# A change to a kernel

A Trainium2 kernel in Tile. Each change is traced through the code before it is run; then its result is given, and at the end why.

## The inputs

From the reference program:

~~~python
kernel_name = 'mk_conv_seq_d2_conv_nchw128_3ca195'
~~~

The reference program's inputs, by name, type and shape:

~~~text
x: float32 [32, 128, 56, 56]
L0_conv_dw_kernel: float32 [128, 1, 7, 7]
L0_conv_dw_bias: float32 [128]
L0_conv_ln_gamma: float32 [128]
L0_conv_ln_beta: float32 [128]
L0_conv_Wg: float32 [128, 8]
L0_conv_bg: float32 [8]
L0_conv_W1: float32 [8, 128, 512]
L0_conv_b1: float32 [8, 512]
L0_conv_W2: float32 [8, 512, 128]
L0_conv_b2: float32 [8, 128]
L0_conv_layer_scale: float32 [128, 1, 1]
L1_conv_w1: float32 [8, 128]
L1_conv_b1: float32 [8]
L1_conv_g1: float32 [8]
L1_conv_be1: float32 [8]
L1_conv_m1: float32 [8]
L1_conv_v1: float32 [8]
L1_conv_wh: float32 [128, 8]
L1_conv_bh: float32 [128]
L1_conv_ww: float32 [128, 8]
L1_conv_bw: float32 [128]
L1_conv_wc: float32 [128, 128, 3, 3]
L1_conv_bc: float32 [128]
L1_conv_g2: float32 [128]
L1_conv_be2: float32 [128]
L1_conv_m2: float32 [128]
L1_conv_v2: float32 [128]
~~~

## The kernel

This version passes the check below. Parts that the changes do not touch are left out, as marked.

~~~python
from contextlib import ExitStack
import concourse.bass as bass
import concourse.tile as tile
from concourse import mybir
from concourse.masks import make_identity
from concourse._compat import with_exitstack
F32 = mybir.dt.float32
I32 = mybir.dt.int32
U16 = mybir.dt.uint16
F16 = mybir.dt.float16
AF = mybir.ActivationFunctionType
ALU = mybir.AluOpType
AX = mybir.AxisListType
PSUM = bass.MemoryType.PSUM
DRAM = bass.MemoryType.DRAM
N, C, H, W = 32, 128, 56, 56
HW = H * W
T = N * HW
E = 8
CAP = int(1.25 * T / E)
FF = 4 * C
P = 128
NT = T // P
NPAIR = N // 2
TPP = 2 * HW // P
ST = -(-CAP // P)
BLK = 4
CH = 2
RW = C + E + 1
KB = 8
VB = 2
WIN = 2 * H - 1
def bc(ap, shape):
    return ap.to_broadcast(shape)
@with_exitstack
def moe_conv_then_coordatt_kernel(ctx: ExitStack, tc: tile.TileContext, a: dict, out: bass.AP):
    nc = tc.nc
    def after(ins, other):
        tc.add_manual_dep(ins, other.name, mybir.DependencyInfo(mybir.DependencyClass.Sync, mybir.DependencyReason.DATA),
                          reason="the rows that all experts write")
    dram = ctx.enter_context(tc.tile_pool(name="dram", bufs=1, space=DRAM))
    y_d = dram.tile([N, C, HW], F32, name="y_d")
    xn_d = dram.tile([T + P, RW], F32, name="xn_d")
    acc_d = dram.tile([2 * T + E * ST * P, RW], F32, name="acc_d")
    const = ctx.enter_context(tc.tile_pool(name="const", bufs=1))
    def load(name, shape, src, eng=None):
        t = const.tile(list(shape), F32, name=name)
        (eng or nc.sync).dma_start(t, src)
        return t
    ident = const.tile([P, P], F32, name="ident")
    make_identity(nc, ident)
    zeros = const.tile([P, RW], F32, name="zeros")
    nc.gpsimd.memset(zeros, 0.0)
    none = const.tile([P, 1], F32, name="none")
    nc.gpsimd.memset(none, -1.0)
    nc.scalar.dma_start(xn_d[T : T + P, 0 : RW - 1], zeros[:, 0 : RW - 1])
    nc.scalar.dma_start(xn_d[T : T + P, RW - 1 : RW], none)
    gamma_c = load("gamma_c", [C, 1], a["ln_gamma"])
    beta_c = load("beta_c", [C, 1], a["ln_beta"])
    gamma_bc = load("gamma_bc", [P, C], a["ln_gamma"].rearrange("c x -> x c").partition_broadcast(P))
    beta_bc = load("beta_bc", [P, C], a["ln_beta"].rearrange("c x -> x c").partition_broadcast(P))
    wg = load("wg", [C, E], a["Wg"])
    bg_bc = load("bg_bc", [P, E], a["bg"].partition_broadcast(P))
    proj = const.tile([C, C + E], F32, name="proj")
    nc.vector.tensor_scalar(proj[:, 0:C], ident, -1.0 / C, None, ALU.add)
    logit_c = const.tile([P, E], F32, name="logit_c")
    with tc.tile_pool(name="setup", bufs=1) as sp, tc.tile_pool(name="setup_ps", bufs=1, space=PSUM) as spp:
        wgg = sp.tile([C, E], F32, name="wgg")
        nc.vector.tensor_scalar(wgg, wg, gamma_c, None, ALU.mult)
        pw = spp.tile([C, E], F32, name="pw")
        nc.tensor.matmul(pw, lhsT=proj[:, 0:C], rhs=wgg, start=True, stop=True)
        nc.vector.tensor_copy(proj[:, C : C + E], pw)
        beta_w = sp.tile([C, P], F32, name="beta_w")
        nc.vector.tensor_copy(beta_w, bc(beta_c, [C, P]))
        pb = spp.tile([P, E], F32, name="pb")
        nc.tensor.matmul(pb, lhsT=beta_w, rhs=wg, start=True, stop=True)
        nc.vector.tensor_tensor(logit_c, pb, bg_bc, ALU.add)
    with ExitStack() as st:
        cp1 = st.enter_context(tc.tile_pool(name="dwc", bufs=1))
        xp = st.enter_context(tc.tile_pool(name="dwx", bufs=3))
        wp = st.enter_context(tc.tile_pool(name="dww", bufs=3))
        yp = st.enter_context(tc.tile_pool(name="dwy", bufs=3))
        pp = st.enter_context(tc.tile_pool(name="dwp", bufs=8, space=PSUM))
        G = P // 2
        z49 = cp1.tile([P, TPP, RW], F32, name="z49")
        nc.gpsimd.memset(z49, 0.0)
        dwb = cp1.tile([P, C], F32, name="dwb")
# ... lines 88 to 90 left out
        NB = 4
        NI = N // NB
        bands = [cp1.tile([P, 7, G], F32, name=f"band_{k}") for k in range(3)]
        for t in bands:
            nc.gpsimd.memset(t, 0.0)
        for cp in range(C // 2):
            hk = wp.tile([P, 7, H], F32, tag="hk", name=f"hk{cp}")
            xt = xp.tile([P, N, W], F32, tag="xt", name=f"xt{cp}")
# ... lines 99 to 105 left out
            yt = yp.tile([P, 2, N // 2, W], F32, tag="yt", name=f"yt{cp}")
            for b in range(NB // 2):
                acc = [pp.tile([P, NI, W], F32, tag="acc", name=f"acc{cp}_{b}_{c}") for c in range(2)]
# ... lines 109 to 122 left out
                for c in range(2):
                    ch = c * (C // 2) + cp
                    dst = yt[:, c, b * NI : (b + 1) * NI, :]
                    if c == 0:
                        nc.scalar.activation(dst, acc[c], AF.Identity, bias=dwb[:, ch : ch + 1])
                    else:
                        nc.vector.tensor_scalar(dst, acc[c], dwb[:, ch : ch + 1], None, ALU.add)
            for half in range(2):
                for c in range(2):
# ... lines 132 to 139 left out
    prp = pr_stack.enter_context(tc.tile_pool(name="prp", bufs=1))
    prio = prp.tile([P, E, NT], F32, name="prio")
    with ExitStack() as st:
        yp = st.enter_context(tc.tile_pool(name="lny", bufs=2))
        cp1 = st.enter_context(tc.tile_pool(name="lnc", bufs=2))
        xp = st.enter_context(tc.tile_pool(name="lnx", bufs=4))
        sp = st.enter_context(tc.tile_pool(name="lns", bufs=3))
        pp = st.enter_context(tc.tile_pool(name="lnp", bufs=8, space=PSUM))
        halves = ((0, TPP // 2), (TPP // 2, TPP))
        U = TPP - TPP // 2
        rank_e = sp.tile([P, E], F32, name="rank_e", bufs=1)
        for e in range(E):
            nc.gpsimd.memset(rank_e[:, e : e + 1], float(E - e))
        one_u = sp.tile([P, U], F32, name="one_u", bufs=1)
        nc.gpsimd.memset(one_u, 1.0)
        all_e = sp.tile([P, U], F32, name="all_e", bufs=1)
        nc.gpsimd.memset(all_e, float(E))
        yts = {}
        class Unit:
            def __init__(self, i, h):
                self.i, self.h = i, h
                self.j0, self.j1 = halves[h]
                self.n = self.j1 - self.j0
                self.nm = f"{i}_{h}"
            def tile(self, pool, tag, shape=None):
                t = pool.tile(shape or [P, U], F32, tag=tag, name=f"{tag}{self.nm}")
                return t[:, 0 : self.n]
            def over_tokens(self, x):
                return bc(x.unsqueeze(1), [P, self.n, E])
            def over_experts(self, x):
                return bc(x.unsqueeze(2), [P, self.n, E])
            def over_channels(self, x):
                return bc(x.unsqueeze(2), [P, self.n, C])
            def centre(self):
                if self.h == 0:
                    for i in range(len(yts), min(self.i + 2, NPAIR)):
                        yt = yp.tile([C, 2, HW], F32, tag="yt", name=f"lnyt{i}")
                        nc.sync.dma_start(yt, y_d[2 * i : 2 * i + 2].rearrange("n c f -> c n f"))
                        yts[i] = yt.rearrange("c n f -> c (n f)").rearrange("c (p j) -> c j p", j=TPP)
                yf = yts[self.i]
                self.cen = self.tile(cp1, "cen", [P, U, C + E])
                self.var = self.tile(sp, "var")
                for g in range(0, self.n, 3):
                    m = min(3, self.n - g)
                    ps = pp.tile([P, 3, C + E], F32, tag="ps", name=f"lnps{self.nm}_{g}")
                    for j in range(m):
                        nc.tensor.matmul(ps[:, j, :], lhsT=yf[:, self.j0 + g + j, :], rhs=proj, start=True, stop=True)
                    nc.scalar.copy(self.cen[:, g : g + m, :], ps[:, 0:m, :])
                    for j in range(g, g + m):
                        sq = sp.tile([P, C], F32, tag="sq", name=f"sq{self.nm}_{j}")
                        nc.scalar.activation(sq, self.cen[:, j, 0:C], AF.Square, accum_out=self.var[:, j : j + 1])
            def spread(self):
                self.rstd = self.tile(sp, "rstd")
                nc.gpsimd.tensor_scalar(self.var, self.var, 1.0 / C, 1e-6, ALU.mult, ALU.add)
                nc.gpsimd.tensor_tensor(self.rstd, self.var, bc(mhalf, [P, self.n]), ALU.pow)
            def normalise(self):
                n = self.n
                self.row = self.tile(xp, "xn", [P, U, RW])
                xn = self.row[:, :, 0:C]
                rstd = self.rstd
                nc.vector.tensor_tensor(xn, self.cen[:, :, 0:C], self.over_channels(rstd), ALU.mult)
                l = self.tile(sp, "lgs", [P, U, E])
                nc.vector.tensor_tensor(l, self.cen[:, :, C : C + E], self.over_experts(rstd), ALU.mult)
                nc.vector.tensor_tensor(xn, xn, bc(gamma_bc.unsqueeze(1), [P, n, C]), ALU.mult)
                nc.gpsimd.tensor_tensor(xn, xn, bc(beta_bc.unsqueeze(1), [P, n, C]), ALU.add)
                nc.vector.tensor_tensor(l, l, self.over_tokens(logit_c), ALU.add)
                t = self.tile(sp, "gt", [P, U, E])
                self.oh = [self.tile(sp, f"oh{k}", [P, U, E]) for k in range(2)]
                self.m = [self.tile(sp, f"m{k}") for k in range(2)]
                self.first, second = self.tile(sp, "first"), self.tile(sp, "second")
                for k in range(2):
                    nc.vector.tensor_reduce(self.m[k], l, AX.X, ALU.max)
                    nc.vector.tensor_tensor(t, l, self.over_experts(self.m[k]), ALU.is_equal)
                    nc.vector.tensor_tensor(t, t, self.over_tokens(rank_e), ALU.mult)
                    mx = (self.first, second)[k]
                    nc.vector.tensor_reduce(mx, t, AX.X, ALU.max)
                    nc.vector.tensor_tensor(self.oh[k], self.over_tokens(rank_e), self.over_experts(mx), ALU.is_equal)
                    if k == 0:
                        nc.vector.scalar_tensor_tensor(l, self.oh[0], -3.0e38, l, ALU.mult, ALU.add)
                nc.vector.tensor_tensor(self.m[1], self.m[1], self.m[0], ALU.subtract)
            def exp(self):
                nc.scalar.activation(self.m[1], self.m[1], AF.Exp)
            def gates(self):
                n, mx, w0, w1 = self.n, self.m[1], self.tile(sp, "w0"), self.tile(sp, "w1")
                one = one_u[:, 0:n]
                t = self.tile(sp, "gt2", [P, U, E])
# ... lines 226 to 242 left out
        mhalf = sp.tile([P, 1], F32, name="mhalf", bufs=1)
# ... lines 244 to 256 left out
    with ExitStack() as st:
        rc = st.enter_context(tc.tile_pool(name="rc", bufs=1))
        rp = st.enter_context(tc.tile_pool(name="rt", bufs=1))
        sp = st.enter_context(tc.tile_pool(name="rts", bufs=2))
        rpp = st.enter_context(tc.tile_pool(name="rtp", bufs=2, space=PSUM))
        ones = rc.tile([P, P], F32, name="ones")
        nc.gpsimd.memset(ones, 1.0)
        ones_h = rc.tile([P, P], F16, name="ones_h")
        nc.gpsimd.memset(ones_h, 1.0)
        ones_t = rc.tile([P, NT], F16, name="ones_t")
        nc.gpsimd.memset(ones_t, 1.0)
        before = rc.tile([P, P], F32, name="before")
        nc.gpsimd.affine_select(out=before, in_=ones, compare_op=ALU.is_gt, fill=0.0,
                                base=0, pattern=[[1, P]], channel_multiplier=-1)
        before_h = rc.tile([P, P], F16, name="before_h")
        nc.vector.tensor_copy(before_h, before)
        behind_h = rc.tile([P, P], F16, name="behind_h")
# ... lines 274 to 276 left out
        ii = rc.tile([P, ST], I32, name="ii")
        iota_h = rc.tile([P, ST], F32, name="iota_h")
        nc.gpsimd.iota(ii, pattern=[[1, ST]], base=0, channel_multiplier=0)
        nc.vector.tensor_copy(iota_h, ii)
        kk = rc.tile([P, KB], I32, name="kk")
        iota_k = rc.tile([P, KB], F32, name="iota_k")
        nc.gpsimd.iota(kk, pattern=[[1, KB]], base=0, channel_multiplier=0)
        nc.vector.tensor_copy(iota_k, kk)
        pk = rc.tile([P, KB], F32, name="pk")
        nc.gpsimd.iota(kk, pattern=[[P, KB]], base=0, channel_multiplier=1)
        nc.vector.tensor_copy(pk, kk)
        pcol = pk[:, 0:1]
        spare = rc.tile([P, ST], F32, name="spare")
        nc.vector.tensor_scalar(spare, iota_h, float(P), float(T), ALU.mult, ALU.add)
        nc.vector.tensor_scalar(spare, spare, pcol, None, ALU.add)
        first = rc.tile([P, 1], F32, name="first")
        nc.vector.tensor_copy(first, spare[:, 0:1])
        beyond = rc.tile([P, ST], F32, name="beyond")
        shift = rc.tile([P, 1], F32, name="shift")
        nc.vector.tensor_scalar(shift, pcol, -float(P), None, ALU.add)
        thr = rc.tile([P, E], F32, name="thr")
        nc.vector.memset(thr, 0.5)
        room = rc.tile([P, E], F32, name="room")
        junk = rp.tile([P, NT], F32, name="junk")
        def search(experts):
            cols = slice(experts[0], experts[-1] + 1)
            n = len(experts)
            nm = f"{experts[0]}"
            def counts(op, scalars, name):
                cnt = sp.tile([P, n], F32, tag=f"cnt{n}", name=f"cnt{nm}_{name}")
                for k, e in enumerate(experts):
                    nc.vector.tensor_scalar(junk, prio[:, e, :], scalars[:, k : k + 1], None, op, ALU.add,
                                            accum_out=cnt[:, k : k + 1])
                    if k % 2 and k < n - 1:
                        yield
                tot = rpp.tile([P, n], F32, tag="r", name=f"tot{nm}_{name}")
                nc.tensor.matmul(tot, lhsT=ones, rhs=cnt, start=True, stop=True)
                return tot
            for b in range(1, 25):
                mid = sp.tile([P, n], F32, tag=f"mid{n}", name=f"mid{nm}_{b}")
# ... lines 317 to 319 left out
                enough = sp.tile([P, n], F32, tag=f"enough{n}", name=f"enough{nm}_{b}")
# ... lines 321 to 326 left out
        def route(e, idx):
            nm = f"_{e}"
            tl = lambda n, shape, dt: rp.tile(list(shape), dt, tag=n, name=n + nm)
# ... lines 330 to 335 left out
            ps = rpp.tile([P, NPAIR], F32, tag="r", name=f"pre{nm}")
# ... lines 337 to 341 left out
            yield
            keep = tl("keep", [P, NT], F16)
            nc.vector.scalar_tensor_tensor(keep, nth, room[:, e : e + 1], eq, ALU.is_le, ALU.mult)
            yield
            nc.vector.scalar_tensor_tensor(keep, prio[:, e, :], thr[:, e : e + 1], keep, ALU.is_gt, ALU.add)
            yield
            gone = tl("gone", [P, NT], F16)
            nc.vector.tensor_tensor_scan(gone, ones_t, keep, 0.0, ALU.add, ALU.subtract)
            n = tl("n", [P, 1], F16)
            nc.vector.tensor_scalar(n, gone[:, NT - 1 : NT], -1.0, float(NT), ALU.mult, ALU.add)
            base = rpp.tile([P, 2], F32, tag="r", name=f"base{nm}")
            nc.tensor.matmul(base[:, 0:1], lhsT=before_h, rhs=n, start=True, stop=True)
            nc.tensor.matmul(base[:, 1:2], lhsT=ones_h, rhs=n, start=True, stop=True)
            yield
            bi = tl("bi", [P, 1], I32)
            nc.vector.tensor_copy(bi, base[:, 0:1])
            nc.vector.tensor_copy(idx[2], base[0:1, 1:2])
            lo = tl("lo", [P, 1], I32)
            nc.vector.tensor_scalar(lo, bi, P - 1, None, ALU.bitwise_and)
            nc.vector.tensor_scalar(bi, bi, 7, None, ALU.logical_shift_right)
            room_l = tl("room_l", [P, 1], F32)
            nc.vector.tensor_scalar(room_l, lo, -1.0, float(P), ALU.mult, ALU.add)
            h0 = tl("h0", [P, 1], F32)
            nc.vector.tensor_copy(h0, bi)
            yield
            v = tl("v", [P, KB * P], U16)
            nc.vector.memset(v[:, 0:P], 0)
            nc.vector.memset(v[:, P + NT : KB * P], 0)
            nc.vector.scalar_tensor_tensor(v[:, P : P + NT], gone, room_l, keep, ALU.add, ALU.mult)
            yield
            bit = tl("bit", [P, P + NT], U16)
            W_ = P + NT
            for b in range(10):
# ... lines 375 to 392 left out
            ps = rpp.tile([P, 2, ST], F32, tag="r", name=f"ids{nm}")
# ... lines 394 to 408 left out
            nc.vector.tensor_tensor(q, q, a, ALU.subtract)
            nc.vector.tensor_scalar(q, q, shift, None, ALU.add)
            nc.vector.tensor_scalar(pair, q, -float(TPP // 2), 1.0 / TPP, ALU.add, ALU.mult)
            nc.vector.tensor_scalar(pair, pair, float(3 << 22), -float(3 << 22), ALU.add, ALU.add)
            nc.vector.scalar_tensor_tensor(q, pair, float(TPP * (P - 1)), q, ALU.mult, ALU.add)
            yield
            nc.vector.scalar_tensor_tensor(a, a, float(TPP), q, ALU.mult, ALU.add)
            nc.vector.tensor_tensor(a, a, spare, ALU.subtract)
            nc.vector.scalar_tensor_tensor(a, ps[:, 0, :], 0.0, a, ALU.is_gt, ALU.mult)
            nc.vector.tensor_tensor(a, a, spare, ALU.add)
            yield
            nc.vector.tensor_scalar(idx[0], a, first, None, ALU.min)
            nc.vector.tensor_scalar(beyond, a, float(T), float(e * ST * P), ALU.is_ge, ALU.mult)
            nc.vector.scalar_tensor_tensor(idx[1], a, float(T), beyond, ALU.add, ALU.add)
            yield
        cp1 = st.enter_context(tc.tile_pool(name="fc", bufs=1))
        wp = st.enter_context(tc.tile_pool(name="fw", bufs=2))
        xp = st.enter_context(tc.tile_pool(name="fx", bufs=7))
        tp = st.enter_context(tc.tile_pool(name="ft", bufs=2))
        hp = st.enter_context(tc.tile_pool(name="fh", bufs=2))
        op = st.enter_context(tc.tile_pool(name="fo", bufs=4))
        xsp = st.enter_context(tc.tile_pool(name="fs", bufs=2))
        ptp = st.enter_context(tc.tile_pool(name="fpt", bufs=1, space=PSUM))
        php = st.enter_context(tc.tile_pool(name="fph", bufs=3, space=PSUM))
        pyp = st.enter_context(tc.tile_pool(name="fpy", bufs=2, space=PSUM))
        NF = FF // P
        ls_bc = cp1.tile([P, C], F32, name="ls_bc")
        nc.sync.dma_start(ls_bc, a["layer_scale"].partition_broadcast(P))
        b1 = cp1.tile([P, E, NF], F32, name="b1")
        nc.sync.dma_start(b1, a["b1"])
        b2 = cp1.tile([P, E, C], F32, name="b2")
        nc.sync.dma_start(b2, a["b2"].rearrange("e c -> (e c)").unsqueeze(0).partition_broadcast(P)
                          .rearrange("p x (e c) -> p (x e) c", e=E))
        nc.vector.tensor_tensor(b2, b2, bc(ls_bc.unsqueeze(1), [P, E, C]), ALU.mult)
        tiles = [(t, min(P, CAP - t * P)) for t in range(ST)]
        blocks = [tiles[i : i + BLK] for i in range(0, ST, BLK)]
        def gather(e, i, idx):
            xg = xp.tile([P, BLK, RW], F32, tag="xg", name=f"xg{e}_{i}")
            for k, (t, n) in enumerate(blocks[i]):
                nc.gpsimd.indirect_dma_start(
                    out=xg[0:n, k, :], out_offset=None, in_=xn_d[:, :],
                    in_offset=bass.IndirectOffsetOnAxis(ap=idx[0][0:n, t : t + 1], axis=0),
                )
            return xg
        def front(e, i, w1, xg):
            N_ = sum(n for _, n in blocks[i])
            pt = ptp.tile([C, BLK * P], F32, tag="pt", name=f"pt{e}_{i}")
            for k, (t, n) in enumerate(blocks[i]):
                nc.tensor.transpose(pt[:, k * P : k * P + n], xg[0:n, k, 0:C], ident[0:n, 0:n])
            xt = tp.tile([C, BLK * P], F32, tag="xt", name=f"fxt{e}_{i}")
            nc.vector.tensor_copy(xt[:, 0:N_], pt[:, 0:N_])
            ht = hp.tile([P, NF, BLK * P], F32, tag="ht", name=f"ht{e}_{i}")
            for f in range(NF):
                ph = php.tile([P, BLK * P], F32, tag="ph", name=f"ph{e}_{i}_{f}")
                nc.tensor.matmul(ph[:, 0:N_], lhsT=w1[:, f * P : (f + 1) * P], rhs=xt[:, 0:N_], start=True, stop=True)
                nc.scalar.activation(ht[:, f, 0:N_], ph[:, 0:N_], AF.Gelu, bias=b1[:, e, f : f + 1])
            return ht
        def back(e, i, w2, ht, xg, idx):
            py = pyp.tile([P, BLK, C], F32, tag="py", name=f"py{e}_{i}")
            for k, (t, n) in enumerate(blocks[i]):
                for f in range(NF):
                    nc.tensor.matmul(py[0:n, k, :], lhsT=ht[:, f, k * P : k * P + n], rhs=w2[:, f, :],
                                     start=(f == 0), stop=(f == NF - 1))
            nb, t0 = len(blocks[i]), blocks[i][0][0]
            own = sp.tile([P, BLK], F32, tag="own", name=f"own{e}_{i}")
            row = sp.tile([P, BLK], I32, tag="row", bufs=4, name=f"row{e}_{i}")
            yo = op.tile([P, BLK, RW], F32, tag="yo", name=f"yo{e}_{i}")
            ys = xsp.tile([P, BLK, C], F32, tag="ys", name=f"ys{e}_{i}")
            whole = [x for x in blocks[i] if x[1] == P]
            parts = [(0, len(whole), P)] if whole else []
            parts += [(k, k + 1, n) for k, (t, n) in enumerate(blocks[i]) if n < P]
            for k0, k1, n in parts:
                nc.vector.tensor_scalar(own[0:n, k0:k1], xg[0:n, k0:k1, RW - 1], float(e), None, ALU.is_equal)
                nc.vector.scalar_tensor_tensor(row[0:n, k0:k1], own[0:n, k0:k1], -float(T), idx[1][0:n, t0 + k0 : t0 + k1],
                                               ALU.mult, ALU.add)
                for k in range(k0, k1):
                    nc.scalar.activation(yo[0:n, k, :], xg[0:n, k, :], AF.Copy, scale=own[0:n, k : k + 1])
                shape = [n, k1 - k0, C]
                y, x = ys[0:n, k0:k1, :], yo[0:n, k0:k1, 0:C]
                nc.vector.tensor_tensor(y, py[0:n, k0:k1, :], bc(b2[0:n, e : e + 1, :], shape), ALU.add)
                nc.vector.tensor_tensor(y, y, bc(xg[0:n, k0:k1, C + e : C + e + 1], shape), ALU.mult)
                nc.vector.tensor_tensor(x, x, y, ALU.add)
            return yo, row
        def scatter(e, i, yo, row):
            for k, (t, n) in enumerate(blocks[i]):
                d = nc.gpsimd.indirect_dma_start(
                    out=acc_d[:, :], out_offset=bass.IndirectOffsetOnAxis(ap=row[0:n, k : k + 1], axis=0),
                    in_=yo[0:n, k, :], in_offset=None,
                )
                tc.declare_no_dep(d.ins, group="acc", reason="a token's first and second expert have a row each")
                tc.add_to_no_dep_group("acc", d.ins)
        def new_idx(e):
            return [rc.tile([P, ST], I32, name=f"idx0_{e}"), rc.tile([P, ST], F32, name=f"idx1_{e}"),
                    rc.tile([1, 1], I32, name=f"taken_{e}")]
        def weights(e):
            w1 = wp.tile([C, FF], F32, tag="w1", name=f"w1_{e}")
            nc.sync.dma_start(w1, a["W1"][e])
            w2 = wp.tile([P, NF, C], F32, tag="w2", name=f"w2_{e}")
            nc.sync.dma_start(w2, a["W2"][e].rearrange("(f p) c -> p f c", p=P))
            nc.gpsimd.tensor_tensor(w2, w2, bc(ls_bc.unsqueeze(1), [P, NF, C]), ALU.mult)
            return w1, w2
        NB_ = len(blocks)
        AHEAD = 2
        FREE = 4
        chunks = [range(s, s + CH) for s in range(FREE, NB_ - 1, CH)]
        chunks[-1] = range(chunks[-1].start, NB_ + AHEAD)
        assert chunks[-1].start >= AHEAD and NB_ - 1 in chunks[-1]
        xgs, hts, yos = {}, {}, {}
        def step(e, s, idx, w):
            if AHEAD <= s + AHEAD < NB_:
                xgs[e, s + AHEAD] = gather(e, s + AHEAD, idx)
            if 0 <= s < NB_:
                hts[e, s] = front(e, s, w[0], xgs[e, s])
            if 0 < s <= NB_:
                yos[e, s - 1] = back(e, s - 1, w[1], hts.pop((e, s - 1)), xgs.pop((e, s - 1)), idx)
            if s >= AHEAD:
                scatter(e, s - AHEAD, *yos.pop((e, s - AHEAD)))
        def first_gathers(e, idx):
            for i in range(AHEAD):
                xgs[e, i] = gather(e, i, idx)
        idxs = [new_idx(e) for e in range(E)]
        found = set()
        def routing():
            for group in ((0,), (1, 2), (3, 4, 5, 6, 7)):
                yield from search(group)
                for e in group:
                    yield from route(e, idxs[e])
                    found.add(e)
        todo_routing = routing()
        def routed(e):
            while e not in found:
                next(todo_routing)
        def some_routing(n):
            for _ in range(n):
                next(todo_routing, None)
        routed(0)
        w = weights(0)
        first_gathers(0, idxs[0])
        for e in range(E):
            w_next = None
            _, (taken,) = nc.values_load_multi_w_load_instructions(
                idxs[e][2], min_val=0, max_val=CAP, skip_runtime_bounds_check_because="it counts an expert's tokens")
            for s in range(FREE):
                step(e, s, idxs[e], w)
                some_routing(2)
            if e + 1 < E:
                w_next = weights(e + 1)
            for c, todo in enumerate(chunks):
                if c == len(chunks) - 1 and e + 1 < E:
                    routed(e + 1)
                    first_gathers(e + 1, idxs[e + 1])
                with tc.If(taken > (todo.start - AHEAD) * BLK * P, preferred_fallthrough_block=True):
                    for s in todo:
                        step(e, s, idxs[e], w)
                some_routing(4)
            w = w_next
        fence = []
        for k in range(4):
            yo = op.tile([P, BLK, RW], F32, tag="yo", name=f"yo_end{k}")
            fence.append(nc.vector.memset(yo[:, :, 0:1], 0.0).ins)
    pr_stack.close()
    with ExitStack() as st:
        cp1 = st.enter_context(tc.tile_pool(name="cc", bufs=1))
        xp = st.enter_context(tc.tile_pool(name="cx", bufs=2))
        kp = st.enter_context(tc.tile_pool(name="ck", bufs=4))
        sp = st.enter_context(tc.tile_pool(name="cs", bufs=2))
        op = st.enter_context(tc.tile_pool(name="co", bufs=3))
        vp = st.enter_context(tc.tile_pool(name="cv", bufs=VB))
        ptp = st.enter_context(tc.tile_pool(name="cpt", bufs=2, space=PSUM))
        psp = st.enter_context(tc.tile_pool(name="cps", bufs=1, space=PSUM))
        pcp = st.enter_context(tc.tile_pool(name="cpc", bufs=5, space=PSUM))
        MIP = 8
        def vec(name, n):
            t = cp1.tile([n, 1], F32, name=f"v_{name}")
            nc.sync.dma_start(t, a[name])
            return t
        wc = cp1.tile([C, 3, 3, C], F32, name="wc")
        nc.sync.dma_start(wc.rearrange("c h w o -> c (h w) o"), a["wc"])
        wk = [wc[:, 0], cp1.tile([C, 3, C], F32, name="wk1"), cp1.tile([C, 3, C], F32, name="wk2"), wc[:, 2]]
# ... lines 588 to 592 left out
        w1t = cp1.tile([C, MIP], F32, name="w1t")
        nc.sync.dma_start(w1t, a["w1"])
        wht = cp1.tile([MIP, C], F32, name="wht")
        nc.sync.dma_start(wht, a["wh"])
        wwt = cp1.tile([MIP, C], F32, name="wwt")
# ... lines 598 to 601 left out
        def folded(g, be, mean, v, b, n):
            vg, vb, vm, vv, vbias = (vec(x, n) for x in (g, be, mean, v, b))
            s = cp1.tile([n, 1], F32, name=f"s_{g}")
            o = cp1.tile([n, 1], F32, name=f"o_{g}")
            mh = cp1.tile([n, 1], F32, name=f"mh_{g}")
# ... lines 607 to 617 left out
        for k in range(2):
            t = cp1.tile([C, H + 2, W + 2], F32, name=f"pad{k}")
            nc.gpsimd.memset(t, 0.0)
            pads.append(t)
        QT = 7
        L = H + W
        def load_pair(i):
            x1 = xp.tile([C, 2, HW], F32, tag="x1", name=f"x1_{i}")
            nc.sync.dma_start(x1, a["x"][2 * i : 2 * i + 2].rearrange("n c h w -> c n (h w)"))
            return x1
        def combine(i, q, x1):
            j0 = i * TPP + q * QT
            xn = kp.tile([P, QT, C], F32, tag="cxn", name=f"cxn{i}_{q}")
            x2 = kp.tile([P, QT, C], F32, tag="cx2", name=f"cx2{i}_{q}")
            for t, r0 in ((xn, j0 * P), (x2, T + j0 * P)):
                d = nc.sync.dma_start(t, acc_d[r0 : r0 + QT * P, 0:C].rearrange("(j p) c -> p j c", p=P))
                for x in fence:
                    after(d.ins, x)
            nc.gpsimd.tensor_tensor(xn, xn, x2, ALU.add)
            xf = x1.rearrange("c n f -> c (n f)")
            for g in range(0, QT, 4):
                n = min(4, QT - g)
                pt = ptp.tile([C, 4 * P], F32, tag="pt", name=f"cpt{i}_{q}_{g}")
                for j in range(n):
                    nc.tensor.transpose(pt[:, j * P : (j + 1) * P], xn[:, g + j, :], ident)
                cols = slice((q * QT + g) * P, (q * QT + g + n) * P)
                nc.vector.tensor_tensor(xf[:, cols], pt[:, 0 : n * P], xf[:, cols], ALU.add)
        def attend(i, im, x1):
            img = x1[:, im, :].rearrange("c (h w) -> c h w", h=H)
            nm = f"{i}_{im}"
            qs = sp.tile([C, L, 4], F32, tag="qs", name=f"qs{nm}")
            nc.vector.tensor_reduce(qs[:, 0:H, :], img.rearrange("c h (q v) -> c h q v", q=4), AX.X, ALU.add)
            nc.vector.tensor_reduce(qs[:, H:L, :], img.rearrange("c (q v) w -> c w q v", q=4), AX.X, ALU.add)
            ab = sp.tile([C, L], F32, tag="ab", name=f"ab{nm}")
            sm = sp.tile([C, L], F32, tag="sm", name=f"sm{nm}")
            nc.vector.tensor_tensor(ab, qs[:, :, 0], qs[:, :, 1], ALU.add)
            nc.vector.tensor_tensor(sm, qs[:, :, 2], qs[:, :, 3], ALU.add)
            nc.vector.tensor_tensor(sm, sm, ab, ALU.add)
            nc.vector.tensor_scalar(sm, sm, 1.0 / 56, None, ALU.mult)
            nc.vector.scalar_tensor_tensor(sm, ab, 1.0 / 28, sm, ALU.mult, ALU.add)
            nc.vector.scalar_tensor_tensor(sm, qs[:, :, 0], 1.0 / 14, sm, ALU.mult, ALU.add)
            pa = psp.tile([C, 2, L], F32, tag="pa", name=f"cpa{nm}")
            py = pa[0:MIP, 0, :]
            nc.tensor.matmul(py, lhsT=w1t, rhs=sm, start=True, stop=True)
            z = sp.tile([MIP, L], F32, tag="z", name=f"z{nm}")
            r = sp.tile([MIP, L], F32, tag="r", name=f"r{nm}")
            nc.vector.tensor_scalar(z, py, s1, o1, ALU.mult, ALU.add)
            nc.vector.tensor_scalar(r, z, 3.0, 0.0, ALU.add, ALU.max)
            nc.vector.scalar_tensor_tensor(z, r, 6.0, z, ALU.min, ALU.mult)
            ah = sp.tile([C, H], F32, tag="ah", name=f"ah{nm}")
            aw = sp.tile([C, W], F32, tag="aw", name=f"aw{nm}")
            ph, pw = pa[:, 1, 0:H], pa[:, 1, H:L]
            nc.tensor.matmul(ph, lhsT=wht, rhs=z[:, 0:H], start=True, stop=True)
            nc.tensor.matmul(pw, lhsT=wwt, rhs=z[:, H:L], start=True, stop=True)
            nc.scalar.activation(ah, ph, AF.Sigmoid, bias=bh)
            nc.scalar.activation(aw, pw, AF.Sigmoid, bias=bw)
            pad = pads[im]
            inner = pad[:, 1 : H + 1, 1 : W + 1]
            nc.vector.tensor_tensor(img, img, bc(aw.unsqueeze(1), [C, H, W]), ALU.mult)
            nc.vector.tensor_tensor(inner, img, bc(ah.unsqueeze(2), [C, H, W]), ALU.mult)
            v = vp.tile([C, 4, H // 2, W + 2], F32, tag="v", name=f"v{nm}")
            d = [pad[:, k : k + H : 2, :] for k in range(3)] + [pad[:, 3 : H + 2 : 2, :]]
            for k, (x, y, f) in enumerate(((0, 2, ALU.subtract), (1, 2, ALU.add), (2, 1, ALU.subtract), (1, 3, ALU.subtract))):
                nc.gpsimd.tensor_tensor(v[:, k], d[x], d[y], f)
            return v
        RP = 7
        def conv(i, im, ch, v):
# ... lines 685 to 687 left out
            for k in (1, 2, 0, 3):
                m[k] = pcp.tile([C, RP, W], F32, tag="pc", name=f"pc{nm}_{k}")
# ... lines 690 to 692 left out
            y = op.tile([C, RP, 2, W], F32, tag="y", name=f"y{nm}")
            m1 = op.tile([C, RP, W], F32, tag="m1", name=f"m1{nm}")
# ... lines 695 to 699 left out
            ot = op.tile([C, 2 * RP, W], F32, tag="ot", name=f"ot{nm}")
            nc.scalar.activation(ot, y.rearrange("c r t w -> c (r t) w"), AF.Silu, bias=o2, scale=s2)
            nc.scalar.dma_start(out[2 * i + im][:, 2 * ch * RP : 2 * (ch + 1) * RP, :], ot)
        NCH = H // 2 // RP
        NQ = TPP // QT
        todo = []
# ... lines 706 to 754 left out
def kernel(**inputs):
# ... lines 756 to 762 left out
    for name, v in _layout(_np, {k: _np.asarray(x) for k, x in inputs.items()}).items():
        v = _np.ascontiguousarray(v)
        arrays[f"in_{name}"] = v
        args[name] = nc.dram_tensor(f"in_{name}", v.shape, _mybir.dt.from_np(v.dtype), kind="ExternalInput").ap()
    out = nc.dram_tensor("out_0", (N, C, H, W), F32, kind="ExternalOutput").ap()
# ... lines 768 to 772 left out
~~~

## The check

Each version is built for the chip and then run in the instruction-level simulator with its race detector on. The run must end, and the outputs must be finite and agree with the reference within bounds. A version can fail by a data race, a semaphore race, a deadlock, NaN or inf, wrong values, a read of memory that it has not written, or a refusal by the build. The simulator fills memory that was never written with NaN and refuses most reads of bytes that still belong to an earlier tile. Tile gives a tile its slot at its first write; tiles of one tag take their slots in the order in which the code first writes them, while other ready work may be reordered; a deadlock over slots is found when the kernel is built.

## Change 1, to the kernel above

~~~diff
--- before.py
+++ after.py
@@ -25,7 +25,8 @@
 TPP = 2 * HW // P
 ST = -(-CAP // P)
 BLK = 4
-CH = 2
+CH = 4
+NC_ = -(-ST // (BLK * CH))
 RW = C + E + 1
 KB = 8
 VB = 2
@@ -58,7 +59,6 @@
     gamma_c = load("gamma_c", [C, 1], a["ln_gamma"])
     beta_c = load("beta_c", [C, 1], a["ln_beta"])
     gamma_bc = load("gamma_bc", [P, C], a["ln_gamma"].rearrange("c x -> x c").partition_broadcast(P))
-    beta_bc = load("beta_bc", [P, C], a["ln_beta"].rearrange("c x -> x c").partition_broadcast(P))
     wg = load("wg", [C, E], a["Wg"])
     bg_bc = load("bg_bc", [P, E], a["bg"].partition_broadcast(P))
     proj = const.tile([C, C + E], F32, name="proj")
@@ -141,7 +141,7 @@
     prio = prp.tile([P, E, NT], F32, name="prio")
     with ExitStack() as st:
         yp = st.enter_context(tc.tile_pool(name="lny", bufs=2))
-        cp1 = st.enter_context(tc.tile_pool(name="lnc", bufs=2))
+        cp1 = st.enter_context(tc.tile_pool(name="lnc", bufs=3))
         xp = st.enter_context(tc.tile_pool(name="lnx", bufs=4))
         sp = st.enter_context(tc.tile_pool(name="lns", bufs=3))
         pp = st.enter_context(tc.tile_pool(name="lnp", bufs=8, space=PSUM))
@@ -168,8 +168,6 @@
                 return bc(x.unsqueeze(1), [P, self.n, E])
             def over_experts(self, x):
                 return bc(x.unsqueeze(2), [P, self.n, E])
-            def over_channels(self, x):
-                return bc(x.unsqueeze(2), [P, self.n, C])
             def centre(self):
                 if self.h == 0:
                     for i in range(len(yts), min(self.i + 2, NPAIR)):
@@ -179,17 +177,24 @@
                 yf = yts[self.i]
                 self.cen = self.tile(cp1, "cen", [P, U, C + E])
                 self.var = self.tile(sp, "var")
+                if self.h == 1:
+                    self.sq = cp1.tile([P, U, C], F32, tag="sqs", name=f"sqs{self.nm}", bufs=1)[:, 0 : self.n]
                 for g in range(0, self.n, 3):
                     m = min(3, self.n - g)
                     ps = pp.tile([P, 3, C + E], F32, tag="ps", name=f"lnps{self.nm}_{g}")
                     for j in range(m):
                         nc.tensor.matmul(ps[:, j, :], lhsT=yf[:, self.j0 + g + j, :], rhs=proj, start=True, stop=True)
                     nc.scalar.copy(self.cen[:, g : g + m, :], ps[:, 0:m, :])
-                    for j in range(g, g + m):
-                        sq = sp.tile([P, C], F32, tag="sq", name=f"sq{self.nm}_{j}")
-                        nc.scalar.activation(sq, self.cen[:, j, 0:C], AF.Square, accum_out=self.var[:, j : j + 1])
+                    if self.h == 0:
+                        for j in range(m):
+                            sq = sp.tile([P, C], F32, tag="sq", name=f"sq{self.nm}_{g}_{j}")
+                            nc.scalar.activation(sq, ps[:, j, 0:C], AF.Square, accum_out=self.var[:, g + j : g + j + 1])
+                    else:
+                        nc.scalar.activation(self.sq[:, g : g + m, :], ps[:, 0:m, 0:C], AF.Square)
             def spread(self):
                 self.rstd = self.tile(sp, "rstd")
+                if self.h == 1:
+                    nc.vector.tensor_reduce(self.var, self.sq, AX.X, ALU.add)
                 nc.gpsimd.tensor_scalar(self.var, self.var, 1.0 / C, 1e-6, ALU.mult, ALU.add)
                 nc.gpsimd.tensor_tensor(self.rstd, self.var, bc(mhalf, [P, self.n]), ALU.pow)
             def normalise(self):
@@ -197,11 +202,11 @@
                 self.row = self.tile(xp, "xn", [P, U, RW])
                 xn = self.row[:, :, 0:C]
                 rstd = self.rstd
-                nc.vector.tensor_tensor(xn, self.cen[:, :, 0:C], self.over_channels(rstd), ALU.mult)
+                for j in range(n):
+                    nc.vector.scalar_tensor_tensor(xn[:, j, :], self.cen[:, j, 0:C], rstd[:, j : j + 1], gamma_bc,
+                                                   ALU.mult, ALU.mult)
                 l = self.tile(sp, "lgs", [P, U, E])
                 nc.vector.tensor_tensor(l, self.cen[:, :, C : C + E], self.over_experts(rstd), ALU.mult)
-                nc.vector.tensor_tensor(xn, xn, bc(gamma_bc.unsqueeze(1), [P, n, C]), ALU.mult)
-                nc.gpsimd.tensor_tensor(xn, xn, bc(beta_bc.unsqueeze(1), [P, n, C]), ALU.add)
                 nc.vector.tensor_tensor(l, l, self.over_tokens(logit_c), ALU.add)
                 t = self.tile(sp, "gt", [P, U, E])
                 self.oh = [self.tile(sp, f"oh{k}", [P, U, E]) for k in range(2)]
@@ -289,6 +294,8 @@
         spare = rc.tile([P, ST], F32, name="spare")
         nc.vector.tensor_scalar(spare, iota_h, float(P), float(T), ALU.mult, ALU.add)
         nc.vector.tensor_scalar(spare, spare, pcol, None, ALU.add)
+        to_come = rc.tile([1, NC_], F32, name="to_come")
+        nc.vector.tensor_scalar(to_come, iota_h[0:1, 0:NC_], -float(CH * BLK * P), float(BLK * P - 1), ALU.mult, ALU.add)
         first = rc.tile([P, 1], F32, name="first")
         nc.vector.tensor_copy(first, spare[:, 0:1])
         beyond = rc.tile([P, ST], F32, name="beyond")
@@ -356,6 +363,10 @@
             bi = tl("bi", [P, 1], I32)
             nc.vector.tensor_copy(bi, base[:, 0:1])
             nc.vector.tensor_copy(idx[2], base[0:1, 1:2])
+            left = tl("left", [1, NC_], F32)
+            nc.vector.tensor_scalar(left, to_come, base[0:1, 1:2], 0.0, ALU.add, ALU.max)
+            nc.vector.tensor_scalar(idx[3], left, float((CH + 1) * BLK * P - 1), None, ALU.min)
+            nc.vector.tensor_scalar(idx[3], idx[3], (BLK * P).bit_length() - 1, None, ALU.logical_shift_right)
             lo = tl("lo", [P, 1], I32)
             nc.vector.tensor_scalar(lo, bi, P - 1, None, ALU.bitwise_and)
             nc.vector.tensor_scalar(bi, bi, 7, None, ALU.logical_shift_right)
@@ -421,12 +432,13 @@
             nc.vector.tensor_scalar(beyond, a, float(T), float(e * ST * P), ALU.is_ge, ALU.mult)
             nc.vector.scalar_tensor_tensor(idx[1], a, float(T), beyond, ALU.add, ALU.add)
             yield
+        FO = 3 * CH
         cp1 = st.enter_context(tc.tile_pool(name="fc", bufs=1))
         wp = st.enter_context(tc.tile_pool(name="fw", bufs=2))
-        xp = st.enter_context(tc.tile_pool(name="fx", bufs=7))
+        xp = st.enter_context(tc.tile_pool(name="fx", bufs=4 * CH))
         tp = st.enter_context(tc.tile_pool(name="ft", bufs=2))
         hp = st.enter_context(tc.tile_pool(name="fh", bufs=2))
-        op = st.enter_context(tc.tile_pool(name="fo", bufs=4))
+        op = st.enter_context(tc.tile_pool(name="fo", bufs=FO))
         xsp = st.enter_context(tc.tile_pool(name="fs", bufs=2))
         ptp = st.enter_context(tc.tile_pool(name="fpt", bufs=1, space=PSUM))
         php = st.enter_context(tc.tile_pool(name="fph", bufs=3, space=PSUM))
@@ -442,14 +454,12 @@
         nc.vector.tensor_tensor(b2, b2, bc(ls_bc.unsqueeze(1), [P, E, C]), ALU.mult)
         tiles = [(t, min(P, CAP - t * P)) for t in range(ST)]
         blocks = [tiles[i : i + BLK] for i in range(0, ST, BLK)]
-        def gather(e, i, idx):
-            xg = xp.tile([P, BLK, RW], F32, tag="xg", name=f"xg{e}_{i}")
+        def gather(e, i, idx, xg):
             for k, (t, n) in enumerate(blocks[i]):
                 nc.gpsimd.indirect_dma_start(
                     out=xg[0:n, k, :], out_offset=None, in_=xn_d[:, :],
                     in_offset=bass.IndirectOffsetOnAxis(ap=idx[0][0:n, t : t + 1], axis=0),
                 )
-            return xg
         def front(e, i, w1, xg):
             N_ = sum(n for _, n in blocks[i])
             pt = ptp.tile([C, BLK * P], F32, tag="pt", name=f"pt{e}_{i}")
@@ -471,7 +481,7 @@
                                      start=(f == 0), stop=(f == NF - 1))
             nb, t0 = len(blocks[i]), blocks[i][0][0]
             own = sp.tile([P, BLK], F32, tag="own", name=f"own{e}_{i}")
-            row = sp.tile([P, BLK], I32, tag="row", bufs=4, name=f"row{e}_{i}")
+            row = sp.tile([P, BLK], I32, tag="row", bufs=FO, name=f"row{e}_{i}")
             yo = op.tile([P, BLK, RW], F32, tag="yo", name=f"yo{e}_{i}")
             ys = xsp.tile([P, BLK, C], F32, tag="ys", name=f"ys{e}_{i}")
             whole = [x for x in blocks[i] if x[1] == P]
@@ -499,33 +509,39 @@
                 tc.add_to_no_dep_group("acc", d.ins)
         def new_idx(e):
             return [rc.tile([P, ST], I32, name=f"idx0_{e}"), rc.tile([P, ST], F32, name=f"idx1_{e}"),
-                    rc.tile([1, 1], I32, name=f"taken_{e}")]
+                    rc.tile([1, 1], I32, name=f"taken_{e}"), rc.tile([1, NC_], I32, name=f"parts_{e}")]
         def weights(e):
             w1 = wp.tile([C, FF], F32, tag="w1", name=f"w1_{e}")
             nc.sync.dma_start(w1, a["W1"][e])
             w2 = wp.tile([P, NF, C], F32, tag="w2", name=f"w2_{e}")
             nc.sync.dma_start(w2, a["W2"][e].rearrange("(f p) c -> p f c", p=P))
             nc.gpsimd.tensor_tensor(w2, w2, bc(ls_bc.unsqueeze(1), [P, NF, C]), ALU.mult)
+            pb = rpp.tile([P, NF], F32, tag="r", name=f"pb_{e}")
+            for f in range(NF):
+                nc.tensor.matmul(pb[:, f : f + 1], lhsT=w1[:, f * P : (f + 1) * P], rhs=beta_c, start=True, stop=True)
+            nc.vector.tensor_tensor(b1[:, e, :], pb, b1[:, e, :], ALU.add)
             return w1, w2
-        NB_ = len(blocks)
-        AHEAD = 2
-        FREE = 4
-        chunks = [range(s, s + CH) for s in range(FREE, NB_ - 1, CH)]
-        chunks[-1] = range(chunks[-1].start, NB_ + AHEAD)
-        assert chunks[-1].start >= AHEAD and NB_ - 1 in chunks[-1]
-        xgs, hts, yos = {}, {}, {}
-        def step(e, s, idx, w):
-            if AHEAD <= s + AHEAD < NB_:
-                xgs[e, s + AHEAD] = gather(e, s + AHEAD, idx)
-            if 0 <= s < NB_:
-                hts[e, s] = front(e, s, w[0], xgs[e, s])
-            if 0 < s <= NB_:
-                yos[e, s - 1] = back(e, s - 1, w[1], hts.pop((e, s - 1)), xgs.pop((e, s - 1)), idx)
-            if s >= AHEAD:
-                scatter(e, s - AHEAD, *yos.pop((e, s - AHEAD)))
-        def first_gathers(e, idx):
-            for i in range(AHEAD):
-                xgs[e, i] = gather(e, i, idx)
+        chunks = [range(c * CH, min((c + 1) * CH, len(blocks))) for c in range(NC_)]
+        xgs, yos = {}, {}
+        def compute(e, c, w):
+            todo = chunks[c]
+            hts = {}
+            for s in (*todo, todo.stop):
+                if s in todo:
+                    hts[s] = front(e, s, w[0], xgs[e, s])
+                if s - 1 in todo:
+                    yos[e, s - 1] = back(e, s - 1, w[1], hts.pop(s - 1), xgs.pop((e, s - 1)), idxs[e])
+        def taken_blocks(e, c, parts, do):
+            n = len(chunks[c])
+            for k in tc.Switch({mybir.EngineType.Pool: parts[c]}, n + 1):
+                for s in chunks[c][:k]:
+                    do(s)
+        def gathers(e, c, parts):
+            for s in chunks[c]:
+                xgs[e, s] = xp.tile([P, BLK, RW], F32, tag="xg", name=f"xg{e}_{s}")
+            taken_blocks(e, c, parts, lambda s: gather(e, s, idxs[e], xgs[e, s]))
+        def scatters(e, c, parts):
+            taken_blocks(e, c, parts, lambda s: scatter(e, s, *yos[e, s]))
         idxs = [new_idx(e) for e in range(E)]
         found = set()
         def routing():
@@ -541,29 +557,37 @@
         def some_routing(n):
             for _ in range(n):
                 next(todo_routing, None)
-        routed(0)
+        def counted(e):
+            routed(e)
+            _, parts = nc.values_load_multi_w_load_instructions(
+                idxs[e][3], engines=[mybir.EngineType.Pool], min_val=0, max_val=CH,
+                skip_runtime_bounds_check_because="it is limited to the blocks of a chunk")
+            return parts
+        parts = {0: counted(0)}
+        gathers(0, 0, parts[0])
         w = weights(0)
-        first_gathers(0, idxs[0])
         for e in range(E):
-            w_next = None
             _, (taken,) = nc.values_load_multi_w_load_instructions(
                 idxs[e][2], min_val=0, max_val=CAP, skip_runtime_bounds_check_because="it counts an expert's tokens")
-            for s in range(FREE):
-                step(e, s, idxs[e], w)
-                some_routing(2)
-            if e + 1 < E:
-                w_next = weights(e + 1)
-            for c, todo in enumerate(chunks):
-                if c == len(chunks) - 1 and e + 1 < E:
-                    routed(e + 1)
-                    first_gathers(e + 1, idxs[e + 1])
-                with tc.If(taken > (todo.start - AHEAD) * BLK * P, preferred_fallthrough_block=True):
-                    for s in todo:
-                        step(e, s, idxs[e], w)
-                some_routing(4)
+            for c in range(NC_):
+                if c + 1 < NC_:
+                    gathers(e, c + 1, parts[e])
+                if c == (1 if e else NC_ - 2) and e + 1 < E:
+                    parts[e + 1] = counted(e + 1)
+                    gathers(e + 1, 0, parts[e + 1])
+                if c:
+                    with tc.If(taken > c * CH * BLK * P, preferred_fallthrough_block=True):
+                        compute(e, c, w)
+                    scatters(e, c - 1, parts[e])
+                else:
+                    compute(e, c, w)
+                some_routing(8)
+                if c == 0 and e + 1 < E:
+                    w_next = weights(e + 1)
+            scatters(e, NC_ - 1, parts[e])
             w = w_next
         fence = []
-        for k in range(4):
+        for k in range(FO):
             yo = op.tile([P, BLK, RW], F32, tag="yo", name=f"yo_end{k}")
             fence.append(nc.vector.memset(yo[:, :, 0:1], 0.0).ins)
     pr_stack.close()
@@ -641,7 +665,7 @@
                 for j in range(n):
                     nc.tensor.transpose(pt[:, j * P : (j + 1) * P], xn[:, g + j, :], ident)
                 cols = slice((q * QT + g) * P, (q * QT + g + n) * P)
-                nc.vector.tensor_tensor(xf[:, cols], pt[:, 0 : n * P], xf[:, cols], ALU.add)
+                nc.vector.scalar_tensor_tensor(xf[:, cols], pt[:, 0 : n * P], beta_c, xf[:, cols], ALU.add, ALU.add)
         def attend(i, im, x1):
             img = x1[:, im, :].rearrange("c (h w) -> c h w", h=H)
             nm = f"{i}_{im}"
~~~

### Trace

1. The diff, in order.
- Constants: `CH = 4`, new `NC_`.
- `beta_bc` is removed; `beta_c` stays in pool `const`.
- LN pools: `lnc` goes from 2 to 3 buffers, with new tag `sqs` (bufs=1).
- `centre`/`spread`: squares are read from PSUM `ps`. For h == 1 they go to `self.sq` and are reduced on VectorE.
- `normalise`: one `scalar_tensor_tensor` per token column `j`; beta is no longer added.
- Routing: new `to_come`, `left`, `idx[3]`.
- FFN pools: `fx` 7 to 16, `fo` 4 to 12, `row` 4 to 12.
- `gather` takes a ready `xg`. `new_idx` gains `parts_`. `weights` adds `pb` (tag `r`) into `b1`.
- The pipeline becomes `compute`, `gathers` and `scatters`, with `tc.Switch` on Pool.
- The fence has 12 memsets. `combine` adds `beta_c`.

2. Sizes. T = 100352, CAP = 15680, ST = 123, so there are 31 blocks. NC_ = ceil(123/16) = 8. Chunks are 0..3, 4..7, ..., 24..27, 28..30, the last holding 3 blocks. The last tile has 15680 - 122*128 = 64 rows.

3. Does LN still fit in SBUF? Bytes per partition: `yt` 2*25088 = 50176; `cen` 3*13600 = 40800; `sqs` 12800; `xn` 4*13700 = 54800; `prio` 25088; const about 2300; `lns` visible tags about 5536*3 + 320 = 16928. The sum is about 202900 against about 208 KiB. Hidden `gates` tiles may add a few KiB; one [P,25,8] tag costs 2400. The printed part fits.

4. Can `sqs` with one buffer block? The next `sqs` write is at the centre of unit u+2 and needs the reduce in `spread(u)`. The driving loop is left out and unchanged. It ran with `cen` at bufs=2, where centre(u+2) already needed `normalise(u)`, which reads the `rstd` made by `spread(u)`. The new demand is weaker, so it closes.

5. Are the squares right and written? `halves` is (0,24),(24,49). For h == 1, n = 25, g = 0,3,...,24, and the last m is 1. `self.sq[:, g : g + m, :]` covers all 25 columns before `tensor_reduce(self.var, self.sq, AX.X, ALU.add)`. For h == 0, `accum_out` fills `var` columns g+j. `ps` takes 3*136*4 = 1632 bytes, one bank, and copy and square are both on ScalarE. It closes.

6. Where does beta go? Rows now hold cen*rstd*gamma. The logits use `logit_c`, which already carries beta@Wg. W1 needs W1ᵀbeta: `pb[:, f]` with lhsT `w1[:, f*P:(f+1)*P]` and rhs `beta_c` is [128,1], the layout of `b1[:, e, f]`. The residual gets beta once, in `combine`, for every token. The algebra agrees.

7. Is `pb` legal? The four matmuls with start=True write different columns of one bank. The Trainium skill's PSUM page says the flag clears bits and not data, so finished columns survive. The add has one PSUM input. Banks: rtp 2 + fpt 1 + fph 3 + fpy 2 = 8, unchanged. A paused `search` or `route` shows one live `r` tile at a time in the printed lines, leaving a second slot for `pb`.

8. `parts` arithmetic. `to_come[c]` = 511 - 2048c. `left` = max(taken + 511 - 2048c, 0), limited to 5*512 - 1 = 2559, then shifted by 9. That is ceil((taken-2048c)/512) within 0..4. For taken = 15680, c = 0 gives 4, c = 3 gives 4, and c = 7 gives floor(1855/512) = 3, matching the last Switch's n + 1 = 4 cases. For taken = 5000: c = 0 and 1 give 4, c = 2 gives floor(1415/512) = 2, c = 3 gives 0. The counts are right.

9. Slots of `xg`. At e >= 1, c = 1, the live tiles are chunk 1 (4), chunk 2 (4) and chunk 0 of e+1 (4), so 12 of 16. Later trips keep 12 at most. `yo`: `compute(c)` makes 4 while chunk c-1 holds 4, so 8 of 12. Slots come from a free pool, so no cycle shows. Growth is 9*2192 + 8*2192 = 37264 bytes; the printed FFN total stays near 160 KB, which fits.

10. Who writes every `xg` that `compute` reads? `gathers` makes a tile for every block of the chunk, but the write is inside `for s in chunks[c][:k]: do(s)`, so only the first k are gathered. For c > 0 `compute` runs under `tc.If(taken > c * CH * BLK * P)`, for c = 0 under no If, and it loops `for s in (*todo, todo.stop)` over all blocks, whatever k is. With taken = 5000 and c = 2, the If holds (5000 > 4096) and k = 2, so blocks 8 and 9 are gathered. Blocks 10 and 11 are still read by `nc.tensor.transpose(pt..., xg[0:n, k, 0:C], ...)`, by `own` and by the Copy activation.

11. Does anything else fill those bytes? There is no memset of `xg`, and `spare` rows are only fetched by a gather that runs. The old `step` gathered full blocks in one branch and read them only behind a later branch with a higher threshold, so this gap is new. The results are harmless to the output, since `scatters` uses the same k, but the read itself happens. For expert 0 in its first 16 tiles the slot lies on bytes that tiles of the closed LN pools wrote; later it holds the bytes of an earlier `xg`. Both kinds are what the check names.

12. Does a partial chunk occur? It needs an expert whose last started chunk is not full. Mean demand is 2T/8 = 25088, above CAP, so balanced gates give taken = 15680 everywhere and step 10 never bites. The inputs are not printed. Both the runtime test on `taken` and the new Switch only pay off if some expert stays under CAP. For such an expert, roughly three counts in four leave at least one ungathered block in a chunk that computes.

13. Remaining places. `yo` is scattered only for k blocks, all written when the If ran. The fence now covers 12 slots, matching `FO`. `w_next` exists before `w = w_next` for e = 7. `counted(1)` is called at c = 6 and later ones at c = 1, each before `parts[e + 1]` is used. `beta_c` and `pt` are legal with one PSUM input. Left-out lines (`_layout`, `conv`, `folded`, `gates`, `kernel`, `route`, `search`) are not judged.

14. Weighing. Beta folding, counts, slots and space close. The one open gap is the `compute` read of blocks that the Switch did not gather. It depends on an expert having fewer tokens than CAP, which the code's own design makes likely. The forecast is a read of bytes never written or still of an earlier tile; if every expert is full, the version should pass.

Verdict before the run: it reads memory that it has not written, or goes out of bounds (chance of passing: 45 in 100).

### Result

The version read memory that it had not written, or went out of bounds.

~~~text
RuntimeError: Attempt to read data for sbuf tensor xg1_15_15187 (id: 1677) accessed memory that's potentially conflicting with
  - xg1_3_13310 (line 541, id: 1542)
~~~

## Trying a fix

Step 10 found it. Block 15 of expert 1 (xg1_15, id 1677) lies in chunk 3: for 6144 < taken <= 7680 the If holds and its gather is skipped. Its read meets xg1_3's bytes (line 541, id 1542). Every xg needs a write before the Switch.

~~~diff
--- before.py
+++ after.py
@@ -540,4 +540,5 @@
             for s in chunks[c]:
                 xgs[e, s] = xp.tile([P, BLK, RW], F32, tag="xg", name=f"xg{e}_{s}")
+                nc.gpsimd.memset(xgs[e, s], 0.0)
             taken_blocks(e, c, parts, lambda s: gather(e, s, idxs[e], xgs[e, s]))
         def scatters(e, c, parts):
~~~

The memset writes all of each xg outside any branch, so each read in compute finds its own tile. Gathers then overwrite the first k blocks, and scatters skip the zero ones. Tile order, 12 of 16 live slots and space stay the same. New are Pool writes that precede the gathers; Tile must order both across the Switch. A later numerical or race fault, hidden by the early stop, is the main risk. Chance of passing: 84 in 100.

The patched version passed the check.

The run confirms that a write of every `xg` ahead of its reads closes the fault; no chip was run. "Every xg needs a write before the Switch" is too strong: a write on each path that `compute` can follow is enough. The patch cures the read but over-orders: gathered blocks are zeroed too, so their gathers wait for a memset. A memset of only the ungathered blocks, in each case of the Switch that `gathers` uses, would give up less. It does not belong in the shared `taken_blocks`, which serves `scatters` too. By the code, the zeroed blocks that stay ungathered never reach the output, so the patch answers the check and changes no result.

## Why change 1 failed

The deciding rule, from the check and the message, is that most reads of bytes still belonging to an earlier tile are refused, even for a result that is dropped. Before the change, every block was gathered in full on a path that any read of it also took.

On a chip the stale rows would probably do no harm: the code keeps blocks apart, and `scatters` sends only the first k. By the code this is a checker-only objection.

The trace in hindsight. The forecast was right, and step 10 decided it, with step 11 naming the stale earlier `xg`. Step 11 is false on the passing kernel: "read them only behind a later branch with a higher threshold". Blocks 0-5 were gathered unconditionally, and the last chunk, `range(28, 33)`, gathered block 30 at s = 28 and read it at s = 30 in the same `tc.If`. The result settles step 12's doubt: at least expert 1 stays under CAP. Steps 3, 4 and 7 leaned partly on left-out lines; the patched version, which passed the check, supports their closings.

To carry over. When a change makes the fill of a tile depend on a runtime count while its reader runs over a whole chunk under a coarser test, check a partly filled chunk: most reads of a block are refused without a write on that path, even if the result is later dropped.
